# A change to a kernel

A Trainium2 kernel in raw Bass. Each change is traced through the code before it is run; then its result is given, and at the end why.

## The inputs

From the reference program:

~~~python
kernel_name = 'mk_vit_tower_d1_tok_img256_r4_5d82d7'
~~~

The reference program's inputs, by name, type and shape:

~~~text
x: float32 [64, 64, 64, 3]
L0_tok_fc0_w: float32 [3, 32]
L0_tok_fc0_b: float32 [32]
L0_tok_sw0: float32 [32, 32, 20, 20]
L0_tok_cw0: float32 [32, 32]
L0_tok_cb0: float32 [32]
L0_tok_sw1: float32 [32, 32, 20, 20]
L0_tok_cw1: float32 [32, 32]
L0_tok_cb1: float32 [32]
L0_tok_sw2: float32 [32, 32, 20, 20]
L0_tok_cw2: float32 [32, 32]
L0_tok_cb2: float32 [32]
L0_tok_sw3: float32 [32, 32, 20, 20]
L0_tok_cw3: float32 [32, 32]
L0_tok_cb3: float32 [32]
L0_tok_fc1_w: float32 [32, 64]
L0_tok_fc1_b: float32 [64]
L0_tok_fc2_w: float32 [64, 1]
L0_tok_fc2_b: float32 [1]
L0_attn_W_Q: float32 [64, 64]
L0_attn_W_K: float32 [64, 64]
L0_attn_W_V: float32 [64, 64]
L0_ffn_gate_w: float32 [64, 64]
L0_ffn_lattice_weights: float32 [64, 64, 64]
L0_ffn_out_w: float32 [64, 64]
L0_ffn_out_b: float32 [64]
L0_ffn_ln_g: float32 [64]
L0_ffn_ln_b: float32 [64]
~~~

## The kernel

This version passes the check below. Parts that the changes do not touch are left out, as marked.

~~~python
from contextlib import ExitStack
import math
import numpy as np
import concourse.bass as bass
from concourse import mybir
F32 = mybir.dt.float32
F32R = mybir.dt.float32r
ALU = mybir.AluOpType
ACT = mybir.ActivationFunctionType
AX_X = mybir.AxisListType.X
IMAGES, HH, WW = 64, 64, 64
CH = 32
MODES = 20
LAYERS = 4
PAIRS = IMAGES // 2
QUARTERS = 4
RING = 4
PAD_N = 96
MIXES = MODES // 2
MIX_STEPS = MIXES
RING_W = 3
GROUP = 16
# ... lines 23 to 25 left out
SLOT = 1024
SLOTS = 4
TOKENS = IMAGES * HH
TILES = TOKENS // 128
D = 64
# ... lines 31 to 34 left out
CT = TILES // CHUNKS
# ... lines 36 to 38 left out
def dft_constants():
    k = np.arange(MODES)
    norm = 1.0 / np.sqrt(HH * WW)
    pos = np.arange(HH)
    angle = 2 * np.pi * np.outer(pos, k) / HH
    cos, sin = np.cos(angle), np.sin(angle)
    twice = np.where(k == 0, 1.0, 2.0)
    fwd_w = np.zeros((4, 32, 2, 2, 32))
    for wh in range(2):
        w = slice(32 * wh, 32 * wh + 32)
# ... lines 49 to 55 stand in the diff
                outer, inner, r, s = 2 * ph + n // 16, n // 4 % 4, n // 2 % 2, n % 2
                a, b = (outer, inner) if parity == 0 else (inner, outer)
                h = 32 * s + 8 * a + 2 * b + r
                for kh in range(MODES):
                    at = kh // 2 * 2
                    fwd_h[parity, :, 0, n, ph, kh % 2, at] = cos[h, kh]
# ... lines 62 to 92 stand in the diff
        mask[:, e, :, e] = 1.0
    return mask.reshape(128, -1)
def attention_constants():
    f = np.float32
    gamma, scale_base = 0.96875, 512.0
    even = np.arange(0, D, 2, dtype=f)
    inv_freq = (f(1.0) / f(10000.0) ** (even / f(D))).astype(f)
    pos = np.arange(HH, dtype=f)
    ang = pos[:, None] * inv_freq[None, :]
    sin, cos = np.sin(ang), np.cos(ang)
    base = (even + f(0.4 * D)) / f(1.4 * D)
    scale = base[None, :] ** (pos[:, None] / f(scale_base))
    rope = np.zeros((128, 4, D), f)
    for k, sc in enumerate((scale, 1.0 / scale)):
        for image in range(2):
            rows = slice(image * HH, image * HH + HH)
            rope[rows, 2 * k, 0::2] = cos * sc
            rope[rows, 2 * k, 1::2] = cos * sc
            rope[rows, 2 * k + 1, 0::2] = -sin * sc
            rope[rows, 2 * k + 1, 1::2] = sin * sc
    decay = np.zeros((128, 128), f)
    for image in range(2):
        for m in range(HH):
            n = np.arange(m, HH)
            decay[image * HH + m, image * HH + n] = gamma ** (n - m)
    select = np.zeros((4, 2, EXPERTS // 4, EB // 4, 2, D), f)
    for e in range(EXPERTS // 4):
        select[:, :, e, e // 2, e % 2, :] = 1.0
    return rope.reshape(128, -1), decay, select.reshape(128, -1)
def flat(t):
    names = " ".join("abcd"[:len(t.shape) - 1])
    return t.rearrange(f"p {names} -> p ({names})") if len(t.shape) > 2 else t
# ... lines 125 to 128 left out
class Front:
    def __init__(self, ctx, nc):
        self.modes = ctx.enter_context(nc.sbuf_tensor("modes", [128, IMAGES, MODES // 2, 32], F32))
        self.space, self.at = flat(self.modes[:]), 0
# ... lines 133 to 142 left out
        self.rows = self.part(2, 512)
# ... lines 144 to 148 left out
    def part(self, *shape):
        n = math.prod(shape)
        self.at += n
# ... lines 152 to 154 left out
        return self.space[:, self.at - n:self.at].rearrange(f"p ({' '.join(names)}) -> p {' '.join(names)}", **sizes)
def store_rows(queue, front, h_dram, g, quarters=range(4)):
    queue.wait_ge(front.rows_set, g + 1)
    dst = h_dram.rearrange("(g i) (s a u r) w -> g a s i u (r w)", i=GROUP, s=2, a=4, u=2)
    for a in quarters:
        for s in range(2):
            queue.dma_start(dst[g, a, s], front.rows[a * 32:(a + 1) * 32, g % 2, s * 256:(s + 1) * 256]).then_inc(
                front.h_stored[g], 16)
def load_tokens(sp, front, h_dram, c):
    src = h_dram.rearrange("(t x) h w -> x h t w", x=2)
    tiles = slice(c * CT, (c + 1) * CT)
    for x in range(2):
        sp.dma_start(front.h[x * HH:(x + 1) * HH, tiles], src[x][:, tiles]).then_inc(front.h_in[c], 16)
def tower(nc, banks, front, ident, ident_in, k_ident, h_dram, wqkv, k_rope, k_decay, x, x_turned, fc0, fc0_t, sw, cwt, cb, fc1_w, fc1_b, fc2_w, fc2_b,
          k_fwd_w, k_fwd_h, k_inv_h, k_inv_w, k_lift_mask):
    act_dram = nc.dram_tensor("act_scratch", (PAIRS, 128, 2 * 4 * 256), F32, kind="Internal").ap()
    with ExitStack() as ctx:
        def sb(name, shape, dt=F32):
            return ctx.enter_context(nc.sbuf_tensor(name, shape, dt))
        def sem(name):
# ... lines 175 to 182 stand in the diff
        fc0_few = sb("fc0_few", [CH, IN_CH])
        first_w = sb("first_w", [128, LIFT_E, CH])
        conv_w = sb("conv_w", [128, LAYERS, CH])
        conv_b = sb("conv_b", [128, LAYERS])
        w1 = sb("w1", [128, HID])
        b1 = sb("b1", [128, 1])
# ... lines 189 to 191 left out
        mode_w = sb("mode_w", [128, RING_W, 2, MODES // 2, 2 * CH])
        act_c = sb("act_c", [128, RING, 2, 4, 256])
        xin = sb("xin", [128, 2, 2, 4, 256])
        turned_w = sb("turned_w", [128, 2, 2, 2, 512])
        turned_h = sb("turned_h", [128, 2, 2, 1024])
        modes = front.modes
        in_modes = flat(act_c[:])[:, 0:2 * QUARTERS * (MODES // 2) * 32].rearrange(
            "p (i k m) -> p i k m", i=2 * QUARTERS, m=32)
        turned_k = sb("turned_k", [128, 2, MODES * CH])
        fc0_span = flat(turned_k[0:CH])[:, 0:LIFT_E * 132]
# ... lines 202 to 209 stand in the diff
        fwd_h_in = sem("fwd_h_in")
        first_half_in = sem("first_half_in")
        few_set = {"dve": sem("few_set_dve"), "act": sem("few_set_act")}
        warm_zeroed = sem("warm_zeroed")
        lift_in = sem("lift_in")
        first_consts_in = sem("first_consts_in")
# ... lines 216 to 222 left out
        act_in = [sem(f"act_in{s}") for s in range(RING)]
        act_stored = [sem(f"act_stored{s}") for s in range(RING)]
# ... lines 225 to 238 left out
        inv_turned = sem("inv_turned")
        summed = sem("summed")
        act_set = sem("act_set")
        fc1_done = sem("fc1_done")
        unit_set = sem("unit_set")
        fc2_done = sem("fc2_done")
# ... lines 245 to 251 stand in the diff
        rest += [(b1[u * HID:(u + 1) * HID], fc1_b.rearrange("(c a) -> c a", a=1)) for u in range(2)]
        rest += [(b2[:, :], fc2_b.rearrange("(a c) -> a c", a=1).broadcast_to([128, 1]))]
        LIFT = 16 * len(lift_consts)
        REST = 16 * len(rest)
        block = ctx.enter_context(nc.Block())
        def forward(f, t):
            return QUARTERS + (f - 1) * PAIRS + t
        def after_turn(f, t):
            return (f - 1) * PAIRS + t + 1
        def after_w_turned(n, ph):
            return 2 * n + ph + 1
        def after_mix(l, u):
            return l * MIX_STEPS + u + 1
        def after_inverse(l, t):
# ... lines 266 to 273 stand in the diff
            return 16 * (l * (PAIRS // RING) + t // RING + 1)
        def mix_sums(rows, side, half):
            at = 4 - 4 * side + 2 * half
            return banks[rows, at:at + 2, :].rearrange("p b n -> p (b n)")
        def head_bank(n, a):
            return n % 2 * 3 + a
        def unit_parts(n):
            shared = slice(0, 1) if n % 2 else slice(3, 4)
            own = slice(1, 4) if n % 2 else slice(0, 3)
            return shared, own
        @block.sync
        def _(sp):
            def load_mode_w(l, pair):
# ... lines 287 to 289 left out
                sp.dma_start(flat(mode_w[:, n % RING_W]), sw[l, pair]).then_inc(mode_w_in[n % RING_W], 16)
            def load_act(l, t):
                if t >= RING:
                    last = (l, t - RING)
                    if l == LAYERS:
                        sp.wait_ge(fc1_done, 2 * (t - RING) + 2)
                else:
                    last = (l - 1, t + PAIRS - RING)
                if last[0] + 1 < LAYERS:
                    sp.wait_ge(act_turned, after_turn(last[0] + 1, last[1]))
                if last[0] < LAYERS:
                    sp.wait_ge(act_stored[t % RING], after_store(*last))
                sp.dma_start(flat(act_c[:, t % RING]), act_dram[t]).then_inc(act_in[t % RING], 16)
            sp.dma_start(flat(turned_w[:, 0, 0]), x_turned[0, :, 0:1024]).then_inc(first_half_in, 16)
            sp.dma_start(flat(fwd_w[:]), k_fwd_w).then_inc(fwd_w_in, 16)
            sp.dma_start(flat(turned_w[:, 0, 1]), x_turned[0, :, 1024:2048]).then_inc(xturned_in[0], 16)
            sp.dma_start(flat(turned_w[:, 1]), x_turned[1]).then_inc(xturned_in[1], 16)
            sp.dma_start(flat(fwd_h[:]), k_fwd_h).then_inc(fwd_h_in, 16)
            for q in range(2, QUARTERS):
                sp.wait_ge(w_done, q - 1)
                sp.dma_start(flat(turned_w[:, q % 2]), x_turned[q]).then_inc(xturned_in[q % 2], 16)
            for dst, src in rest:
                sp.dma_start(dst, src).then_inc(rest_in, 16)
# ... lines 313 to 315 left out
            for q in range(2):
                sp.dma_start(flat(xin[:, q]), x[q]).then_inc(xin_in[q], 16)
            for l in range(LAYERS):
                for pair in range(RING_W, MIXES // 2):
                    load_mode_w(l, pair)
                if l + 1 < LAYERS:
                    for pair in range(RING_W):
# ... lines 323 to 329 stand in the diff
                    if l >= 1 and t + RING < PAIRS:
                        load_act(l, t + RING)
                for t in range(RING):
                    load_act(l + 1, t)
            for t in range(RING, PAIRS):
                load_act(LAYERS, t)
                if t == RING:
                    sp.wait_ge(modes_turned, after_inverse(LAYERS - 1, PAIRS - 1))
                    sp.dma_start(front.w, wqkv).then_inc(front.front_in, 16)
                    sp.dma_start(flat(front.rope), k_rope).then_inc(front.front_in, 16)
                    sp.dma_start(front.decay, k_decay).then_inc(front.front_in, 16)
                if t >= GROUP // 2 + RING and t % (GROUP // 2) == RING:
                    store_rows(sp, front, h_dram, (t - RING) // (GROUP // 2) - 1)
                if t >= GROUP // 2 + RING and t % (GROUP // 2) == RING + 1:
                    c = (t - RING) // (GROUP // 2) - 1
                    sp.wait_ge(front.h_stored[c], H_STORES)
                    load_tokens(sp, front, h_dram, c)
        @block.tensor
        def _(pe):
            def warm_up(n):
                for _ in range(n):
                    nc.tensor.matmul(banks[:, 1, 384:512], w2_at[:, 0:128], w2_at[:, 0:128], start=True, stop=True)
            def dft_w(n):
                for wh in range(2):
                    if n == 0 and wh == 1:
                        pe.wait_ge(xturned_in[0], 16)
                    for i in range(2):
                        for p in range(4):
                            mm = nc.tensor.matmul(banks[i * 64:(i + 1) * 64, 4 + p, :],
# ... lines 359 to 361 left out
                mm.then_inc(w_done, 1)
            def dft_h(n, parity, at=0):
                for ph in range(2):
                    pe.wait_ge(w_turned, after_w_turned(n, ph))
                    for i in range(2):
                        for kwh in range(2):
                            mm = nc.tensor.matmul(banks[kwh * 64:(kwh + 1) * 64, at + i, 0:320],
                                                  fwd_h[i * 64:(i + 1) * 64, parity, ph, :],
                                                  turned_h[i * 64:(i + 1) * 64, n % 2, ph,
                                                           kwh * 320:(kwh + 1) * 320].rearrange(
                                                      "p (b c m) -> p b m c", c=CH, m=2),
                                                  start=(ph == 0), stop=(ph == 1))
                mm.then_inc(h_done, 1)
            def lift(q, e):
# ... lines 376 to 381 left out
                for b in range(4):
                    rows_b = slice(b * 32, (b + 1) * 32)
                    mm = nc.tensor.matmul(banks[rows_b, 2 + n % 2, 0:400], lift_w[rows_b, e, :],
                                          in_modes[rows_b, 2 * q:2 * q + 2, :, 0:MODES], start=True, stop=True)
                mm.then_inc(lifted, 1)
            def mix(l):
                if l == 0:
                    pe.wait_ge(lift_out, PAIRS)
                else:
                    pe.wait_ge(modes_set, forward(l, PAIRS - 1) + 1)
                for u in range(MIX_STEPS):
# ... lines 393 to 398 left out
                    for m in range(5):
                        for side in range(2):
                            for kwh in range(2):
                                to = kwh ^ side
                                rows, rows_to = slice(kwh * 64, (kwh + 1) * 64), slice(to * 64, (to + 1) * 64)
                                k, kh = u // 2 * 2 + side, u % 2 * 5 + m
                                mm = nc.tensor.matmul(mix_sums(rows_to, side, u % 2)[:, m * 128:(m + 1) * 128],
                                                      mode_w[rows, n % RING_W, side, kh, :],
                                                      modes[rows, :, k, 2 * kh:2 * kh + 2], start=True, stop=True)
                    mm.then_inc(mixed, 1)
            def inverse_h(l, t):
                pe.wait_ge(modes_turned, after_inverse(l, t))
# ... lines 411 to 428 stand in the diff
                    pe.wait_ge(xin_in[t // LIFT_E % 2], 16 * (t // (2 * LIFT_E) + 1))
                else:
                    pe.wait_ge(act_in[t % RING], after_load(l, t))
                for q in range(4):
                    for p in range(4):
                        rows_p = slice(p * 32, (p + 1) * 32)
                        w = first_w[rows_p, t % LIFT_E, :] if l == 0 else conv_w[rows_p, l, :]
                        src = xin[rows_p, t // LIFT_E % 2, :, q, :] if l == 0 else act_c[rows_p, t % RING, :, q, :]
                        nc.tensor.matmul(banks[q * 32:(q + 1) * 32, p, :], w, src, start=True, stop=False,
# ... lines 438 to 452 stand in the diff
            pe.wait_ge(fwd_w_in, 16)
            pe.wait_ge(first_half_in, 16)
            dft_w(0)
            pe.wait_ge(first_consts_in, 32)
            pe.wait_ge(fc0_cols_set, 1)
            for e in range(LIFT_E):
                mm = nc.tensor.matmul(banks[:, 3, e * CH:(e + 1) * CH], fc0_cols[:, e, :], conv_w[0:CH, 0, :],
                                      start=True, stop=True)
            mm.then_inc(first_w_filled, 1)
# ... lines 462 to 477 left out
            pe.wait_ge(rest_in, REST)
            for l in range(LAYERS):
                mix(l)
                last = l == LAYERS - 1
                inverse_h(l, 0)
                conv(l, 0)
# ... lines 484 to 491 stand in the diff
                            pe.wait_ge(w_turned, after_w_turned(forward(l + 1, j - 3), 1))
                        else:
                            pe.wait_ge(inv_turned, after_inv_turned(l, j, 1))
                        inverse_h(l, j + 1)
# ... lines 496 to 512 stand in the diff
                    ends = [forward(l + 1, PAIRS - 3 + i) for i in range(3)]
# ... lines 514 to 520 stand in the diff
                    pe.wait_ge(w_turned, after_w_turned(ends[1], 1))
                    dft_w(ends[2])
                    pe.wait_ge(modes_set, ends[0])
                    dft_h(ends[1], parity)
# ... lines 525 to 531 stand in the diff
                    if n % 2 == 0:
                        pe.wait_ge(act_in[n // 2 % RING], after_load(LAYERS, n // 2))
                    if n > 0:
                        pe.wait_ge(unit_set, 2 * (n - 1) + 1)
                    for u in range(2):
                        for a in range(4):
                            mm = nc.tensor.matmul(
                                banks[u * HID:(u + 1) * HID, head_bank(n, a), :], w1[a * CH:(a + 1) * CH, :],
                                act_c[a * CH:(a + 1) * CH, n // 2 % RING, n % 2, 2 * u:2 * u + 2, :].rearrange(
                                    "p b m -> p (b m)"), start=True, stop=True)
                    mm.then_inc(fc1_done, 1)
                if n > 1:
                    done = n - 2
                    i = done % GROUP
                    pe.wait_ge(unit_set, 2 * done + 2)
                    if i == 0 and done > 0:
                        pe.wait_ge(front.rows_set, done // GROUP)
                    for a in range(4):
                        mm = nc.tensor.matmul(banks[a * 32:(a + 1) * 32, 7, :], w2_at[:, i * 32:i * 32 + 32],
                                              unit[done % 3][:, a, :], start=(i == 0), stop=(i == GROUP - 1),
# ... lines 552 to 558 stand in the diff
            src = mix_sums(slice(0, 128), side, half)[:, 0:640].rearrange(
                "p (m i r) -> p i m r", i=IMAGES, r=2)[:, images]
            return dst, src
        @block.gpsimd
        def _(pool):
            nc.gpsimd.memset(modes[:, :, :, MODES:32], 0.0).then_inc(pads_zeroed, 1)
# ... lines 565 to 571 stand in the diff
                    src = act_c[:, t % RING].rearrange("p i q m -> p (i q m)").rearrange(
                        "p (n s w) -> p n s w", s=2, w=WW)[:, :, :, wh * 32:(wh + 1) * 32]
                    dst = turned_w[:, t % 2, wh].rearrange("p i (n c s) -> p (i n) s c", c=CH, s=2)
                    last = nc.vector.transpose(dst, src)
                last.then_inc(act_turned, 1)
            def turn_w(n):
                dve.wait_ge(w_done, n + 1)
                for ph in range(2):
                    if n >= 2 and ph == 0:
                        dve.wait_ge(h_done, n - 1)
                    src = flat(banks[:, 4 + 2 * ph:6 + 2 * ph, :]).rearrange("p (n c s) -> p c n s", c=CH, s=2)
                    dst = turned_h[:, n % 2, ph, :].rearrange("p (b c m) -> p c b m", c=CH, m=2)
                    nc.vector.transpose(dst, src).then_inc(w_turned, 1)
            def turn_h(n, dst, at=0):
                dve.wait_ge(h_done, n + 1)
                src = banks[:, at:at + 2, 0:320].rearrange("p i (k c) -> p i k c", c=CH)
                nc.vector.transpose(dst, src).then_inc(modes_set, 1)
            def turn_modes(l, t):
                if t >= 2:
                    dve.wait_ge(inv_h_done, after_inverse(l, t - 2))
                src = modes[:, 2 * t:2 * t + 2].rearrange("p i (b k) m -> p (i b) k m", k=2)
                dst = turned_k[:, t % 2, :].rearrange("p (n o k) -> p n k o", o=CH, k=2)
                nc.vector.transpose(dst, src).then_inc(modes_turned, 1)
# ... lines 595 to 604 stand in the diff
            nc.vector.memset(w2[:], 0.0)
            dve.drain().then_inc(zeroed, 1)
            dve.wait_ge(zeroed, 1)
            dve.wait_ge(first_consts_in, 32)
            nc.vector.tensor_copy(fc0_places, fc0_few[:].rearrange("c (a b k) -> c a b k", a=1, b=1).broadcast_to(
                [CH, LIFT_E, 4, IN_CH])).then_inc(fc0_cols_set, 1)
            turn_w(0)
            dve.wait_ge(lift_in, LIFT)
            nc.vector.tensor_tensor(lift_w[:], across(fc0_rows[:, :], LIFT_E), along(mask[:, :], CH),
# ... lines 614 to 619 left out
            for l in range(LAYERS):
                last = l == LAYERS - 1
# ... lines 622 to 625 left out
                nc.vector.tensor_copy(*mix_part(MIX_STEPS - 1, 1, slice(0, 4))).then_inc(few_set["dve"], 1)
# ... lines 627 to 630 left out
                nc.vector.tensor_copy(*mix_part(MIX_STEPS - 1, 1, slice(4, IMAGES))).then_inc(mix_out["dve"], 1)
# ... lines 632 to 635 left out
                for j in range(PAIRS):
                    if j + 1 < PAIRS:
                        turn_inverse(l, j + 1)
                    if j + 2 < PAIRS:
                        turn_modes(l, j + 2)
                    if last:
                        continue
# ... lines 643 to 646 left out
                    if 3 <= j < PAIRS - 1:
                        turn_h(forward(l + 1, j - 3), modes[:, 2 * (j - 3):2 * (j - 3) + 2])
                if not last:
                    turn_act(l + 1, PAIRS - 1)
                    turn_w(forward(l + 1, PAIRS - 2))
                    for t in range(PAIRS - 4, PAIRS):
                        if t == PAIRS - 2:
                            turn_w(forward(l + 1, PAIRS - 1))
                        turn_h(forward(l + 1, t), modes[:, 2 * t:2 * t + 2],
                               at=2 if t in (PAIRS - 3, PAIRS - 1) else 0)
# ... lines 657 to 661 left out
            squares = flat(turned_k[:])[:, 0:CT * D].rearrange("p (t d) -> p t d", d=D)
# ... lines 663 to 665 left out
            for g in range(IMAGES // GROUP):
# ... lines 667 to 669 left out
                nc.vector.tensor_scalar(front.rows[:, g % 2, :].rearrange("p (s r w) -> p r s w", s=2, r=4),
                                        banks[:, 7, :].rearrange("p (r s w) -> p r s w", r=4, s=2), b2[:, 0:1], None,
                                        ALU.add).then_inc(front.rows_set, 1)
                if g < IMAGES // GROUP - 1:
                    tiles = slice(g * CT, (g + 1) * CT)
# ... lines 675 to 677 left out
        @block.scalar
        def _(act):
            act.dma_start(fc0_few[:], fc0_t).then_inc(first_consts_in, 16)
            act.dma_start(flat(conv_w[:]), cwt).then_inc(first_consts_in, 16)
            for dst, src in lift_consts:
                act.dma_start(dst, src).then_inc(lift_in, 16)
            act.wait_ge(first_w_filled, 1)
            nc.scalar.copy(flat(first_w[:]), banks[:, 3, 0:LIFT_E * CH]).then_inc(first_w_set, 1)
            for n in range(PAIRS):
                act.wait_ge(lifted, n + 1)
                nc.scalar.copy(modes[:, 2 * n:2 * n + 2, :, 0:MODES],
                               banks[:, 2 + n % 2, 0:400].rearrange(
                                   "p (s k m) -> p s k m", s=2, k=MODES // 2)).then_inc(lift_out, 1)
            for l in range(LAYERS):
# ... lines 692 to 694 left out
                    act.wait_ge(mixed, after_mix(l, u))
                    nc.scalar.copy(*mix_part(u, 0)).then_inc(mix_out["act"], 1)
                act.wait_ge(mixed, after_mix(l, MIX_STEPS - 1))
                nc.scalar.copy(*mix_part(MIX_STEPS - 1, 0, slice(0, 4))).then_inc(few_set["act"], 1)
                nc.scalar.copy(*mix_part(MIX_STEPS - 1, 0, slice(4, IMAGES))).then_inc(mix_out["act"], 1)
                for t in range(PAIRS):
# ... lines 701 to 712 stand in the diff
                if n >= 3:
                    act.wait_ge(fc2_done, n - 2)
                for part in unit_parts(n):
                    at = slice(head_bank(n, part.start), head_bank(n, part.stop))
                    nc.scalar.activation(unit[n % 3][:, part, :], banks[:, at, :], ACT.Gelu,
                                         bias=b1[:, 0:1]).then_inc(unit_set, 1)
# ... lines 719 to 758 left out
EB = EXPERTS // 2
# ... lines 760 to 776 left out
PAIR_OF = expert_pairs()
def transformer(nc, slots, ident, front, h_dram, level_dram, gate_t, lattice, out_wt, out_b, ln_g, ln_b, k_select, out):
    with ExitStack() as ctx:
        def sb(name, shape, dt=F32):
            return ctx.enter_context(nc.sbuf_tensor(name, shape, dt))
        def sem(name):
            return ctx.enter_context(nc.semaphore(name))
# ... lines 784 to 798 left out
        weighted += [flat(qkv[:])[:, 2 * SLOT:3 * SLOT], flat(centred_y[:])]
        rows_of = [flat(turned[:])[:, 0:SLOT], flat(turned[:])[:, SLOT:2 * SLOT], flat(ret_t[:])[:, 0:SLOT],
                   flat(ret_t[:])[:, SLOT:2 * SLOT], flat(straight[:]), flat(crossed[:])]
# ... lines 802 to 811 left out
        sums = sb("ex_sums", [128, 2, CT])
        halves = sb("ex_halves", [128, 2, CT, 4, 2, EXPERTS // 4])
        more = sb("ex_weighted", [128, 4, SLOT])
        weighted += [more[:, b, :] for b in range(4)]
        weighted += [flat(halves[:, b]) for b in range(2)]
# ... lines 817 to 819 left out
        mixed = flat(qkv[:])[:, 0:CHUNKS * 512].rearrange("p (g n) -> p g n", n=512)
# ... lines 821 to 843 left out
        spread = [sem(f"ex_spread{half}") for half in range(2)]
# ... lines 845 to 866 left out
        block = ctx.enter_context(nc.Block())
        def tiles_of(c):
            return slice(c * CT, c * CT + CT)
        def after_weigh(N, half):
            return 2 * DVE_BLOCKS.index(N) + half + 1
        def after_weigh_pool(N):
            return POOL_BLOCKS.index(N) + 1
        @block.sync
        def _(sp):
# ... lines 876 to 882 left out
            sp.dma_start(flat(lattice_w[:]), lattice).then_inc(lattice_in, 16)
            for half in range(2):
                sp.dma_start(out_w[half * D:(half + 1) * D, :], out_wt).then_inc(weights_in, 16)
# ... lines 886 to 907 left out
        @block.tensor
        def _(pe):
# ... lines 910 to 917 left out
            def turn(s, rows, tile_of):
                for j in range(CT):
                    mm = nc.tensor.transpose(s[0:rows, j * 128:(j + 1) * 128], tile_of(j), ident[:, :])
                mm.then_inc(filled, 1)
# ... lines 922 to 924 left out
            def x_turn(c, busy=0):
                s = slot_of("x_turn", c, 0, busy)
                pe.wait_ge(normed_set, c + 1)
                turn(s, D, lambda j: normed[:, c, j, :])
            def project_qkv(c, i, busy=0):
# ... lines 930 to 932 left out
                for j in range(4):
                    at = (4 * i + j) * 128
                    mm = nc.tensor.matmul(s[:, j * 256:j * 256 + 3 * D], normed_t[:, c % 2, at:at + 128],
                                          w[:, :], start=True, stop=True)
                mm.then_inc(filled, 1)
            def qk_turn(c, q, busy=0):
                s = slot_of("qk_turn", c, q, busy)
                pe.wait_ge(roped, 2 * c + q + 1)
                turn(s, D, lambda j: turned[:, c % 2, q, j, :])
            def score(c, busy=0):
# ... lines 943 to 945 left out
                for j in range(CT):
                    at = slice(j * 128, j * 128 + 128)
                    mm = nc.tensor.matmul(s[:, at], qk_t[:, c % 2, 1, at], qk_t[:, c % 2, 0, at],
                                          start=True, stop=True)
                mm.then_inc(filled, 1)
            def attend(c, busy=0):
                s = slot_of("attend", c, 0, busy)
                wait_moved("scores", c)
                for j in range(CT):
                    mm = nc.tensor.matmul(s[:, j * D:(j + 1) * D], ret_t[:, c % 2, j, :],
                                          qkv[:, c % 2, j, 2 * D:3 * D], start=True, stop=True)
                mm.then_inc(filled, 1)
            def y_turn(c, busy=0):
# ... lines 959 to 961 left out
                turn(s, 128, lambda j: flat(y2[:, c * CT + j, :, :]))
            def gate(c, busy=0):
                s = slot_of("gate", c, 0, busy)
                wait_moved("y_turn", c)
                for j in range(CT):
                    at = (c * CT + j) * 128
                    mm = nc.tensor.matmul(s[:, j * 128:j * 128 + PAD_N], y_t[:, at:at + 128], gate_w[:, :],
                                          start=True, stop=True)
                mm.then_inc(filled, 1)
            def s_turn(c, busy=0):
                s = slot_of("s_turn", c, 0, busy)
                pe.wait_ge(halves_set, c + 1)
                turn(s, 128, lambda j: flat(halves[:, c % 2, j]))
            def level_turn(c):
                s = slot_of("level_turn", c)
                turn(s, D, lambda j: level[:, c % 2, j, :])
            def spread_half(N, half):
                i, g = DVE_BLOCKS.index(N), N // EB
                if i >= PB:
                    pe.wait_ge(weigh, 2 * (i - PB) + half + 1)
                at, r = g * SLOT + half * 512, PAIR_OF[N] // (EB // 4)
                rows = slice(r * 32, (r + 1) * 32)
                nc.tensor.matmul(slots[:, i % PB, half * 512:(half + 1) * 512],
                                 select[rows, PAIR_OF[N] % (EB // 4), :], halves_t[rows, at:at + 512],
                                 start=True, stop=True).then_inc(spread[half], 1)
            def gather(N):
# ... lines 988 to 996 left out
                for j in range(2):
                    mm = nc.tensor.matmul(slots[j * D:(j + 1) * D, SLOTS - 1, g % 2 * 512:g % 2 * 512 + 512],
                                          lattice_w[:, PAIR_OF[N], :], weighted[N % WB][:, j * 512:(j + 1) * 512],
                                          start=(n == 0), stop=(n == EB - 1))
                mm.then_inc(gathered, 1)
            def project(g):
                pe.wait_ge(mixed_out, g + 1)
                for half in range(2):
                    rows = slice(half * D, half * D + D)
                    if half == 1:
                        pe.wait_ge(projected_half, g + 1)
                    for j in range(4):
                        at = g % 2 * 512 + (4 * half + j) * D
                        mm = nc.tensor.matmul(slots[:, SLOTS - 1, at:at + D], mixed[rows, g, j * 128:(j + 1) * 128],
                                              out_w[rows, :], start=True, stop=True)
                    mm.then_inc(projected if half else projected_half, 1)
# ... lines 1013 to 1067 left out
            def spread_group(q):
                for half in range(2):
                    for N in range(q * GROUP_OF, min((q + 1) * GROUP_OF, BLOCKS)):
                        if not on_pool(N):
                            spread_half(N, half)
# ... lines 1073 to 1081 left out
        @block.vector
        def _(dve):
# ... lines 1084 to 1102 left out
            def cross(c):
# ... lines 1104 to 1108 left out
                for k in range(2):
                    nc.vector.tensor_tensor(straight[:, k], qkv[:, c % 2, :, k * D:(k + 1) * D],
                                            across(rope[:, 2 * k, :], CT), ALU.mult)
                    swapped = crossed[:, k].rearrange("p t (i r) -> p t i r", r=2)
                    pairs = qkv[:, c % 2, :, k * D:(k + 1) * D].rearrange("p t (i r) -> p t i r", r=2)
                    for r in range(2):
                        table = rope[:, 2 * k + 1, :].rearrange("p (i r) -> p i r", r=2)[:, :, r]
                        last = nc.vector.tensor_tensor(swapped[:, :, :, r], pairs[:, :, :, 1 - r],
# ... lines 1117 to 1168 left out
            def weigh_half(N, half):
                i, g = DVE_BLOCKS.index(N), N // EB
                dve.wait_ge(spread[half], i + 1)
                if half == 0 and N >= WB:
                    dve.wait_ge(gathered, N - WB + 1)
                at = g * SLOT + half * 512
                nc.vector.tensor_tensor(weighted[N % WB][:, half * 512:(half + 1) * 512],
                                        slots[:, i % PB, half * 512:(half + 1) * 512], y_t[:, at:at + 512],
                                        ALU.mult).then_inc(weigh, 1)
            def finish(g, step):
                o, stats, res = centred_o, stats_o[:], result[:, g % 2]
                if step == 0:
                    dve.wait_ge(projected, g + 1)
                    dve.wait_ge(y_shifted, g + 1)
                    at = g % 2 * 512
                    link(nc.vector.tensor_tensor(shifted_y[:, g % 2], slots[:, SLOTS - 1, at:at + 512].rearrange(
# ... lines 1185 to 1279 left out
            for N in range(BLOCKS):
                g, n = N // EB, N % EB
                if not on_pool(N):
                    for half in range(2):
                        weigh_half(N, half)
# ... lines 1285 to 1288 left out
        @block.scalar
        def _(act):
            def move(stage, c, i, dst, cols=slice(0, SLOT), rows=128):
                act.wait_ge(filled, FRONT.filled_at(stage, c, i))
                s = slots[0:rows, FRONT.slot(stage, c, i), cols]
# ... lines 1294 to 1297 left out
                nc.scalar.copy(dst, s).then_inc(moved["act"], 1)
# ... lines 1299 to 1301 left out
            def move_x(c):
                move("x_turn", c, 0, normed_t[:, c % 2, :], rows=D)
            def move_qkv(c, i):
                move("qkv", c, i, qkv[:, c % 2, 4 * i:4 * i + 4, :])
            def move_qk(c, q):
                move("qk_turn", c, q, qk_t[:, c % 2, q, :], rows=D)
# ... lines 1308 to 1322 left out
            def move_level(c):
                if c >= 2:
                    act.wait_ge(level_stored[c - 2], 16)
                move("level_turn", c, 0, level_t[:, c % 2, :], rows=D)
            def round_select():
                act.wait_ge(select_in, 16)
                nc.scalar.copy(flat(select[:]), select_raw[:]).then_inc(select_set, 1)
# ... lines 1330 to 1416 left out
        @block.gpsimd
# ... lines 1418 to 1441 left out
def build(nc, x, x_turned, fc0, fc0_t, sw, cwt, cb, fc1_w, fc1_b, fc2_w, fc2_b, wqkv, gate_t, lattice,
          out_wt, out_b, ln_g, ln_b, k_fwd_w, k_fwd_h, k_inv_h, k_inv_w, k_lift_mask,
          k_rope, k_decay, k_select,
          k_ident, out):
    h_dram = nc.dram_tensor("h_scratch", (IMAGES, HH, WW), F32, kind="Internal").ap()
    level_dram = nc.dram_tensor("level_scratch", (EXPERTS, TOKENS), F32, kind="Internal").ap()
    with (
        nc.psum_tensor("slots", [128, SLOTS, SLOT], F32) as slots,
        nc.sbuf_tensor("ident", [128, 128], F32) as ident,
        nc.semaphore("ident_in") as ident_in,
        ExitStack() as ctx,
    ):
        banks = slots[:].rearrange("p s n -> p (s n)").rearrange("p (b n) -> p b n", n=512)
        front = Front(ctx, nc)
        tower(nc, banks, front, ident, ident_in, k_ident, h_dram, wqkv, k_rope, k_decay, x, x_turned, fc0, fc0_t, sw, cwt, cb, fc1_w, fc1_b, fc2_w, fc2_b,
              k_fwd_w, k_fwd_h, k_inv_h, k_inv_w, k_lift_mask)
        transformer(nc, slots, ident, front, h_dram, level_dram, gate_t, lattice, out_wt, out_b, ln_g, ln_b, k_select, out)
def kernel(**inputs):
# ... lines 1460 to 1465 left out
    half = MODES // 2
    sw = _np.stack([f[f"{t}sw{n}"] for n in range(LAYERS)]).reshape(LAYERS, CH, CH, half, 2, 2, half)
    sw = sw.transpose(0, 5, 4, 1, 6, 3, 2)
    paired = _np.zeros(sw.shape[:6] + (2, CH), _np.float32)
    for khh in range(2):
        paired[:, :, khh, :, :, :, khh] = sw[:, :, khh]
    x = _np.concatenate([f["x"], _np.ones((IMAGES, HH, WW, 1), _np.float32)], axis=3)
    folded = x.reshape(QUARTERS, LIFT_E, 2, 2, 4, 4, 2, WW, IN_CH)
    fc0 = _np.concatenate([f[t + "fc0_w"], f[t + "fc0_b"][None, :]], axis=0)
    wq, wk = f["L0_attn_W_Q"], f["L0_attn_W_K"]
    fwd_w, fwd_h, inv_h, inv_w = dft_constants()
    rope, decay, select = attention_constants()
    arrays = {
        "x": folded.transpose(0, 4, 1, 8, 2, 5, 6, 3, 7).reshape(QUARTERS, 128, 2 * 4 * 256),
        "x_turned": folded.reshape(QUARTERS, LIFT_E, 2, 2, 4, 4, 2, 2, 32, IN_CH).transpose(
            0, 4, 8, 7, 2, 5, 6, 1, 9, 3).reshape(QUARTERS, 128, 2 * 2 * 512),
        "fc0": _np.tile(fc0, (128 // IN_CH, 1)), "fc0_t": fc0.T,
        "sw": paired.reshape(LAYERS, 128, half // 2, 2 * half * 2 * CH).transpose(0, 2, 1, 3),
        "cwt": _np.tile(_np.stack([f[f"{t}cw{n}"].T for n in range(LAYERS)], axis=1).reshape(CH, -1), (4, 1)),
        "cb": _np.stack([f[f"{t}cb{n}"] for n in range(LAYERS)], axis=1),
# ... lines 1486 to 1488 left out
        "gate_t": f["L0_ffn_gate_w"].T,
        "lattice": f["L0_ffn_lattice_weights"].reshape(EXPERTS // 2, 2, D, D).transpose(
            1, 2, 0, 3).reshape(128, -1),
        "out_wt": f["L0_ffn_out_w"].T, "out_b": f["L0_ffn_out_b"],
        "ln_g": f["L0_ffn_ln_g"], "ln_b": f["L0_ffn_ln_b"],
        "k_fwd_w": fwd_w, "k_fwd_h": fwd_h, "k_inv_h": inv_h, "k_inv_w": inv_w, "k_lift_mask": lift_mask(),
# ... lines 1495 to 1501 left out
    out = nc.dram_tensor("out_0_dram", (IMAGES, HH, WW), _mybir.dt.float32, kind="ExternalOutput").ap()
# ... lines 1503 to 1505 left out
~~~

## The check

Each version is built for the chip and then run in the instruction-level simulator with its race detector on. The run must end, and the outputs must be finite and agree with the reference within bounds. A version can fail by a data race, a semaphore race, a deadlock, NaN or inf, wrong values, a read of memory that it has not written, or a refusal by the build. The simulator fills memory that was never written with NaN and refuses most reads of bytes that still belong to an earlier tile.

## Change 1, to the kernel above

~~~diff
--- before.py
+++ after.py
@@ -49,7 +49,7 @@
         fwd_w[:, :, wh, 0, :MODES] = norm * twice * cos[w]
         fwd_w[:, :, wh, 1, :MODES] = -norm * twice * sin[w]
     fwd_h = np.zeros((2, 2, 2, 32, 2, 2, 32))
-    inv_h = np.zeros((2, 2, 2, 32, 2, 32))
+    inv_h = np.zeros((2, 2, 2, 32, 2, 2, 32))
     for parity in range(2):
         for ph in range(2):
             for n in range(32):
@@ -62,31 +62,30 @@
                     fwd_h[parity, :, 0, n, ph, kh % 2, at + 1] = -sin[h, kh]
                     fwd_h[parity, :, 1, n, ph, kh % 2, at] = sin[h, kh]
                     fwd_h[parity, :, 1, n, ph, kh % 2, at + 1] = cos[h, kh]
-        for n in range(32):
-            outer, inner, r = n // 8, n // 2 % 4, n % 2
-            a, b = (outer, inner) if parity == 0 else (inner, outer)
-            h = 8 * a + 2 * b + r
-            for kh in range(MODES):
-                at = kh // 2 * 2
-                inv_h[parity, :, kh % 2, at, 0, n] = cos[h, kh]
-                inv_h[parity, :, kh % 2, at, 1, n] = sin[h, kh]
-                inv_h[parity, :, kh % 2, at + 1, 0, n] = -sin[h, kh]
-                inv_h[parity, :, kh % 2, at + 1, 1, n] = cos[h, kh]
+        for p in range(4):
+            for n in range(32):
+                half, s, q, r = n // 16, n // 8 % 2, n // 2 % 4, n % 2
+                if p // 2 != half:
+                    continue
+                a, b = (p, q) if parity == 0 else (q, p)
+                h = 32 * s + 8 * a + 2 * b + r
+                for kh in range(MODES):
+                    at = kh // 2 * 2
+                    inv_h[parity, :, kh % 2, at, p % 2, 0, n] = cos[h, kh]
+                    inv_h[parity, :, kh % 2, at, p % 2, 1, n] = sin[h, kh]
+                    inv_h[parity, :, kh % 2, at + 1, p % 2, 0, n] = -sin[h, kh]
+                    inv_h[parity, :, kh % 2, at + 1, p % 2, 1, n] = cos[h, kh]
     kw = np.arange(MODES)
     place, kwh = kw % MIXES, kw // MIXES
     places = 16 * (kwh ^ place % 2) + place
-    inv_w = np.zeros((2, 2, 2, 32, 2, WW))
-    for swapped in range(2):
-        for block in range(2):
-            for s in range(2):
-                sign = -1.0 if s * (block ^ swapped) else 1.0
-                inv_w[swapped, block, 0, places, s] = sign * norm * cos.T
-                inv_w[swapped, block, 1, places, s] = -sign * norm * sin.T
+    inv_w = np.zeros((2, 2, 32, WW))
+    inv_w[:, 0, places] = norm * cos.T
+    inv_w[:, 1, places] = -norm * sin.T
     f32 = np.float32
     return (fwd_w.reshape(128, -1).astype(f32),
             fwd_h.reshape(2, 128, -1).transpose(1, 0, 2).reshape(128, -1).astype(f32),
             inv_h.reshape(2, 128, -1).transpose(1, 0, 2).reshape(128, -1).astype(f32),
-            inv_w.reshape(2, 128, -1).transpose(1, 0, 2).reshape(128, -1).astype(f32))
+            inv_w.reshape(128, -1).astype(f32))
 def lift_mask():
     mask = np.zeros((4, LIFT_E, IN_CH, LIFT_E), np.float32)
     for e in range(LIFT_E):
@@ -175,8 +174,8 @@
             return ctx.enter_context(nc.semaphore(name))
         fwd_w = sb("fwd_w", [128, 2, 64])
         fwd_h = sb("fwd_h", [128, 2, 2, 64])
-        inv_h = sb("inv_h", [128, 2, 64])
-        inv_w = sb("inv_w", [128, 2, 128])
+        inv_h = sb("inv_h", [128, 2, 128])
+        inv_w = sb("inv_w", [128, WW])
         lift_w = sb("lift_w", [128, LIFT_E, CH])
         mask = sb("lift_mask", [128, LIFT_E])
         fc0_rows = sb("fc0_rows", [128, CH])
@@ -202,8 +201,8 @@
         fc0_cols = fc0_span[:, 0:LIFT_E * 128].rearrange("c (e n) -> c e n", n=128)
         fc0_places = fc0_span.rearrange("c (e n) -> c e n", n=132)[:, :, 0:128].rearrange(
             "c e (p m) -> c e p m", p=4)[:, :, :, 0:IN_CH]
-        inv_out = sb("inv_out", [128, 2, 2, 4, 4, CH, 2])
-        unit = [inv_out[:, b].rearrange("p i a b o r -> p (i a b o r)").rearrange("p (a n) -> p a n", a=4)
+        inv_out = sb("inv_out", [128, 2, 2, 2, 2, 4, CH, 2])
+        unit = [inv_out[:, b].rearrange("p i a s b o r -> p (i a s b o r)").rearrange("p (a n) -> p a n", a=4)
                 for b in range(2)]
         unit += [flat(xin[:, 0]).rearrange("p (a n) -> p a n", a=4)]
         fwd_w_in = sem("fwd_w_in")
@@ -245,7 +244,7 @@
         chain = sem("head_chain")
         w2_set = sem("w2_set")
         lift_consts = [(mask[:, :], k_lift_mask), (fc0_rows[:, :], fc0)]
-        rest = [(flat(inv_h[:]), k_inv_h), (flat(inv_w[:]), k_inv_w)]
+        rest = [(flat(inv_h[:]), k_inv_h), (inv_w[:, :], k_inv_w)]
         rest += [(conv_b[p * CH:(p + 1) * CH], cb) for p in range(4)]
         rest += [(w1[p * CH:(p + 1) * CH], fc1_w) for p in range(4)]
         rest += [(w2[u * HID:(u + 1) * HID, u:u + 1], fc2_w) for u in range(2)]
@@ -266,8 +265,8 @@
             return l * PAIRS + t + 1
         def after_inv_turned(l, t, i):
             return l * (2 * PAIRS) + 2 * t + i + 1
-        def after_out(l, t, p):
-            return (l * PAIRS + t) * 4 + p + 1
+        def after_out(l, t, two):
+            return (l * PAIRS + t) * 2 + two + 1
         def after_load(l, t):
             return 16 * ((l - 1) * (PAIRS // RING) + t // RING + 1)
         def after_store(l, t):
@@ -323,7 +322,7 @@
                         load_mode_w(l + 1, pair)
                 for t in range(PAIRS):
                     if l == 0 and t % LIFT_E == LIFT_E - 1:
-                        sp.wait_ge(summed, after_out(0, t, 3))
+                        sp.wait_ge(summed, after_out(0, t, 1))
                     if l == 0 and t % LIFT_E == LIFT_E - 1 and t // LIFT_E + 2 < QUARTERS:
                         q = t // LIFT_E + 2
                         sp.dma_start(flat(xin[:, q % 2]), x[q]).then_inc(xin_in[q % 2], 16)
@@ -411,18 +410,18 @@
                 if t == 0:
                     pe.wait_ge(mix_out["act"], after_mix(l, MIX_STEPS - 1))
                 for i in range(2):
-                    for kwh in range(2):
-                        for khh in range(2):
-                            b, half = 2 * kwh + khh, khh ^ i
-                            mm = nc.tensor.matmul(banks[half * 64:(half + 1) * 64, 4 + 2 * i + kwh, 0:320],
-                                                  inv_h[b * 32:(b + 1) * 32, l % 2, :],
-                                                  turned_k[b * 32:(b + 1) * 32, t % 2, i * 320:(i + 1) * 320],
+                    for s in range(2):
+                        for kwh in range(2):
+                            rows = slice(kwh * 64, (kwh + 1) * 64)
+                            mm = nc.tensor.matmul(banks[s * 64:(s + 1) * 64, 4 + 2 * i + kwh, 0:320],
+                                                  inv_h[rows, l % 2, s * 64:(s + 1) * 64],
+                                                  turned_k[rows, t % 2, i * 320:(i + 1) * 320],
                                                   start=True, stop=True)
                 mm.then_inc(inv_h_done, 1)
             def conv(l, t):
                 if t > 0:
                     pe.wait_ge(inv_turned, after_inv_turned(l, t, 1))
-                    pe.wait_ge(act_set, after_out(l, t - 1, 3))
+                    pe.wait_ge(act_set, after_out(l, t - 1, 1))
                 else:
                     pe.wait_ge(mix_out["dve"], after_mix(l, MIX_STEPS - 1))
                 if l == 0:
@@ -438,15 +437,19 @@
                                          skip_group_check=True)
             def keep_busy(n, b):
                 for _ in range(n):
-                    nc.tensor.matmul(banks[:, b, 384:512], inv_w[:, 0, :], inv_w[:, 0, :], start=True, stop=True)
-            def inverse_w(l, t, p):
+                    nc.tensor.matmul(banks[:, b, 384:512], inv_h[:, 0, :], inv_h[:, 0, :], start=True, stop=True)
+            def inverse_w(l, t, two):
                 for i in range(2):
                     for r in range(2):
-                        at = i * 256 + r * 128
-                        mm = nc.tensor.matmul(
-                            banks[:, p, at:at + 128],
-                            inv_out[:, t % 2, i, p, :, :, r].rearrange("p b o -> p (b o)"),
-                            inv_w[:, i, :], start=False, stop=True, skip_group_check=True)
+                        for s in range(2):
+                            for half in range(2):
+                                for odd in range(2):
+                                    rows, at = slice(odd * 64, (odd + 1) * 64), i * 256 + r * 128 + s * 64
+                                    mm = nc.tensor.matmul(
+                                        banks[half * 64:(half + 1) * 64, 2 * two + odd, at:at + 64],
+                                        inv_out[rows, t % 2, i, two, s, 2 * half:2 * half + 2, :, r].rearrange(
+                                            "p b o -> p (b o)"),
+                                        inv_w[rows, :], start=False, stop=True, skip_group_check=True)
                 mm.then_inc(summed, 1)
             pe.wait_ge(warm_zeroed, 1)
             warm_up(7)
@@ -484,8 +487,7 @@
                 pe.wait_ge(inv_turned, after_inv_turned(l, 0, 1))
                 inverse_w(l, 0, 0)
                 inverse_h(l, 1)
-                for p in range(1, 4):
-                    inverse_w(l, 0, p)
+                inverse_w(l, 0, 1)
                 for j in range(1, PAIRS):
                     if j + 1 < PAIRS:
                         if j >= 3 and not last:
@@ -496,17 +498,15 @@
                     if j >= 4 and not last:
                         pe.wait_ge(modes_set, forward(l + 1, j - 4) + 1)
                     conv(l, j)
-                    for p in range(2):
-                        inverse_w(l, j, p)
+                    inverse_w(l, j, 0)
                     if j >= 2 and not last:
                         pe.wait_ge(act_turned, after_turn(l + 1, j - 2))
                         if j + 1 < PAIRS:
                             pe.wait_ge(inv_turned, after_inv_turned(l, j + 1, 1))
                         dft_w(forward(l + 1, j - 2))
-                    for p in range(2, 4):
-                        inverse_w(l, j, p)
+                    inverse_w(l, j, 1)
                     if j >= 3 and not last:
-                        pe.wait_ge(act_set, after_out(l, j, 1))
+                        pe.wait_ge(act_set, after_out(l, j, 0))
                         dft_h(forward(l + 1, j - 3), (l + 1) % 2)
                 if not last:
                     parity = (l + 1) % 2
@@ -514,7 +514,7 @@
                     pe.wait_ge(act_turned, after_turn(l + 1, PAIRS - 2))
                     pe.wait_ge(w_turned, after_w_turned(ends[0], 1))
                     dft_w(ends[1])
-                    pe.wait_ge(act_set, after_out(l, PAIRS - 1, 3))
+                    pe.wait_ge(act_set, after_out(l, PAIRS - 1, 1))
                     keep_busy(4, 3)
                     dft_h(ends[0], parity, at=2)
                     pe.wait_ge(act_turned, after_turn(l + 1, PAIRS - 1))
@@ -525,7 +525,7 @@
                     pe.wait_ge(modes_set, ends[0] + 1)
                     dft_h(ends[2], parity, at=2)
                     keep_busy(2, 4)
-            pe.wait_ge(act_set, after_out(LAYERS - 1, PAIRS - 1, 3))
+            pe.wait_ge(act_set, after_out(LAYERS - 1, PAIRS - 1, 1))
             pe.wait_ge(w2_set, 1)
             for n in range(IMAGES + 2):
                 if n < IMAGES:
@@ -552,7 +552,7 @@
                                               skip_group_check=True)
                     mm.then_inc(fc2_done, 1)
             for _ in range(4):
-                nc.tensor.matmul(banks[:, 0, 0:128], inv_w[:, 0, :], inv_w[:, 0, :], start=True, stop=True)
+                nc.tensor.matmul(banks[:, 0, 0:128], inv_h[:, 0, :], inv_h[:, 0, :], start=True, stop=True)
         def mix_part(u, side, images=slice(0, IMAGES)):
             k, half = u // 2 * 2 + side, u % 2
             dst = modes[:, images, k, half * 10:half * 10 + 10].rearrange("p i (m r) -> p i m r", r=2)
@@ -565,7 +565,7 @@
         @block.vector
         def _(dve):
             def turn_act(f, t):
-                dve.wait_ge(act_set, after_out(f - 1, t, 3))
+                dve.wait_ge(act_set, after_out(f - 1, t, 1))
                 if t >= 2:
                     dve.wait_ge(w_done, forward(f, t - 2) + 1)
                 for wh in range(2):
@@ -595,10 +595,10 @@
             def turn_inverse(l, t):
                 dve.wait_ge(inv_h_done, after_inverse(l, t))
                 if t >= 2:
-                    dve.wait_ge(summed, after_out(l, t - 2, 3))
+                    dve.wait_ge(summed, after_out(l, t - 2, 1))
                 for i in range(2):
                     src = flat(banks[:, 4 + 2 * i:6 + 2 * i, :]).rearrange("p (n o k) -> p o n k", o=CH, k=2)
-                    dst = inv_out[:, t % 2, i].rearrange("p a b o r -> p o (a b) r")
+                    dst = inv_out[:, t % 2, i].rearrange("p a s b o r -> p o (a s b) r")
                     nc.vector.transpose(dst, src).then_inc(inv_turned, 1)
             nc.vector.memset(w2_at[:], 0.0).then_inc(warm_zeroed, 1)
             nc.vector.memset(fc0_span, 0.0)
@@ -701,12 +701,13 @@
                     if l == 0 and t >= RING:
                         act.wait_ge(act_turned, after_turn(1, t - RING))
                         act.wait_ge(act_stored[t % RING], after_store(0, t - RING))
-                    for p in range(4):
-                        act.wait_ge(summed, after_out(l, t, p))
-                        nc.scalar.activation(act_c[:, t % RING, :, p, :],
-                                             banks[:, p, :].rearrange("p (i m) -> p i m", i=2), ACT.Gelu,
+                    for two in range(2):
+                        at = slice(2 * two, 2 * two + 2)
+                        act.wait_ge(summed, after_out(l, t, two))
+                        nc.scalar.activation(act_c[:, t % RING, :, at, :].rearrange("p i q m -> p q i m"),
+                                             banks[:, at, :].rearrange("p q (i m) -> p q i m", i=2), ACT.Gelu,
                                              bias=conv_b[:, l:l + 1]).then_inc(act_set, 1)
-                    act.wait_ge(act_set, after_out(l, t, 3))
+                    act.wait_ge(act_set, after_out(l, t, 1))
                     act.dma_start(act_dram[t], flat(act_c[:, t % RING])).then_inc(act_stored[t % RING], 16)
             for n in range(IMAGES):
                 act.wait_ge(fc1_done, n + 1)
~~~

### Trace

1. The diff in order.
   - `inv_h` host table becomes `(2,2,2,32,2,2,32)`, filled per p.
   - `inv_w` host table becomes `(2,2,32,WW)`.
   - SBUF `inv_h` is `[128,2,128]` and `inv_w` is `[128,64]`.
   - `inv_out` splits its middle axes into a, s, b, and `unit` is renamed to match.
   - The `rest` DMA for `inv_w` changes its destination view.
   - `after_out` counts 2 per t instead of 4. The sp, pe, dve and act waits follow.
   - `inverse_h` uses 64-row operands into banks 4..7.
   - `keep_busy` and the tail matmuls read `inv_h`.
   - `inverse_w(l,t,two)` uses 64x64 tiles into banks `2*two+odd`.
   - PE loop calls shrink. `turn_inverse` changes its destination view. The ScalarE Gelu covers two banks.

2. Tables. The `inv_h` row is kwh*64 + khh*32 + at. The column is (p%2)*64 + reim*32 + n, with n = half*16 + s*8 + q*2 + r and p = 2*half + p%2. For n=0, p=0 and p=1 are filled; for n=31, p=2 and p=3. All 128 columns are filled. h = 32s+8a+2b+r keeps the parity swap. The old table used the sign (-1)^kh for s=1; cos and sin at h+32 give that sign directly. Flat width is 256 on both host and SBUF. `inv_w[:, 0, places]` has shape (2,20,64) and takes `cos.T` (20,64) by broadcast. Widths agree.

3. `inverse_h`. For i=0, s=0, kwh=0: rows 0-63, output partitions 0-63, bank 4. For kwh=1: rows 64-127, bank 5. For s=1 the outputs are partitions 64-127. The last is i=1, s=1, kwh=1: bank 7. K=64 sums khh=0 and 1 inside one matmul, replacing the later sum over halves. Is one bank shared by two row tiles here? Bank 4+2i+kwh belongs to row tile kwh alone, so no.

4. `turn_inverse`. The source inner 32 is (n k) = 16*kwh + place, matching `places`. The destination `(a s b) r` has strides 512, 256, 64 and 1 in elements; a, s, b merge to 16 at stride 64. Index n = a*16+s*8+b*2+r matches step 2. Unwritten bank columns 320:512 meet zero rows of `inv_w`; earlier `dft_w` writes all 512 columns of banks 4..7 before the first `inverse_h`, so they are finite.

5. `inverse_w` values. For two=0, odd=1, half=1, s=1, r=0, i=0: stationary is rows 64-127, b=2..3, giving (b o)=64 columns at stride 2. Output is partitions 64-127, bank 1, columns 64:128. That is p=1, partitions 32b+o, column s*64+w, the old layout. p = 2*two+odd equals the table's p. The 32 matmuls per call cover two banks of 128x512. Values are right.

6. Counts. `summed` gets 2 per t: t=0 gives 1 and 2, l=0 t=31 gives 64, the last of l=3 gives 256. `act_set` gets one per Gelu, also 2 per t. `after_out(l,t,1)` means both. `dft_h` into banks 0,1 waits `after_out(l,j,0)`, after the Gelu has read both banks. `conv` waits for `after_out(l,t-1,1)`, covering banks 0..3. The sp xin reload waits on `summed` for all of t. Each printed user is converted.

7. Gelu operand: banks `[p, 2, 2, 256]` and act_c with q moved forward, three free dims each. Both are 1024 elements. ScalarE reads PSUM and the head already reads several banks at once. `conv_b` is one bias per partition, unchanged by bank. PE meanwhile writes banks 2,3 or 4..7, disjoint from banks 0,1. Clean.

8. SBUF: `inv_h` gains 512 bytes and `inv_w` loses 768. `unit` still has 2048 elements per b. `keep_busy` and the tail read `inv_h` `[128,128]` after `pe.wait_ge(rest_in, REST)`, so the bytes are written.

9. Can two TensorE writes from different row tiles meet in one bank and quadrant? Within `inverse_w`, odd=0 (rows 0-63) owns bank 2*two and odd=1 (rows 64-127) owns bank 2*two+1: disjoint. The writer before it is `conv`: row tile p (rows 32p..32p+31) writes `banks[q*32:(q+1)*32, p, :]`.
   - Bank 0: conv rows 0-31, inverse_w rows 0-63, overlapping.
   - Bank 1: conv rows 32-63, inverse_w rows 64-127, disjoint row tiles.
   - Bank 2: conv rows 64-95, inverse_w rows 0-63, disjoint.
   - Bank 3: conv rows 96-127, inverse_w rows 64-127, overlapping.

   The old `inverse_w` had K=128, overlapping every conv tile.

10. Is there a wait between them? In `conv(l, j)` no matmul has `then_inc`. The next line is `inverse_w(l, j, 0)`. For t=0, the wait between is `inv_turned`, which says nothing of conv. So no completion of conv p=1 is ever awaited before the second matmul of `inverse_w`, which adds into bank 1, partitions 0-63. PSUM in the Trainium skill says different row tiles may not access one bank at the same time, that hardware does not restrict it, and that software must synchronise them; queue order is not enough for row tiles. The kernel's `project` is built that way: between halves on rows 0-63 and 64-127 in one bank it places `pe.wait_ge(projected_half, g + 1)`.

11. Does program order close it? TensorE in the Trainium skill states matmuls start and end in program order, and the odd=0 matmul shares rows 32-63 with conv p=1. This puts one short matmul between the pair at bank 1, so a real overlap is narrow. It orders starts and ends, but tiles of distinct row groups run concurrently about 4 ns apart, and no semaphore covers the pair. Bank 2 has at least 32 matmuls between but still no awaited completion.

12. Everything arithmetic closes: tables, views, counts and the Gelu reads. What stays open is the unsynchronised same-bank pair, conv row tile 1 against `inverse_w` row tile 64-127 in bank 1, and likewise bank 2. It occurs at every t in every layer from the first `inverse_w(0, 0, 0)`. The forecast is a PSUM conflict reported there, with a real chance that the intermediate matmul and in-order completion are accepted.

Verdict before the run: it fails with a data race (chance of passing: 46 in 100).

### Result

The version passed the check. It also gave the right result on a Trainium2 chip.

## Why change 1 passed

A near version failed with a data race:

~~~text
PsumBankConflict: PSUM bank conflict (core 0): PE WRITE(slots) and the earlier PE WRITE(slots) both use PSUM bank 1, partitions 0-31, and nothing orders them: the earlier instruction is PE instruction #478 and engine PE is only synchronized with PE instructions through #448. PSUM collision: two Tensor Engine matmuls from different row tiles (stationary operands at SBUF partitions 64 and 0, tiling mode 64x64) write the same PSUM bank quadrant (partitions 0-63 and 0-63) without ordering. The PE array runs different row tiles of one tiling mode concurrently; on trn2 this is NRT error 1004 (PSUM_COLLISION) at 4 or more fp32 columns per matmul and silently wrong sums at 1-2 columns.
[cut]
~~~

From that version to this one:

~~~diff
--- before.py
+++ after.py
@@ -63,15 +63,17 @@
                     fwd_h[parity, :, 1, n, ph, kh % 2, at] = sin[h, kh]
                     fwd_h[parity, :, 1, n, ph, kh % 2, at + 1] = cos[h, kh]
-        for n in range(32):
-            outer, inner, r = n // 8, n // 2 % 4, n % 2
-            a, b = (outer, inner) if parity == 0 else (inner, outer)
-            for s in range(2):
+        for p in range(4):
+            for n in range(32):
+                half, s, q, r = n // 16, n // 8 % 2, n // 2 % 4, n % 2
+                if p // 2 != half:
+                    continue
+                a, b = (p, q) if parity == 0 else (q, p)
                 h = 32 * s + 8 * a + 2 * b + r
                 for kh in range(MODES):
                     at = kh // 2 * 2
-                    inv_h[parity, :, kh % 2, at, s, 0, n] = cos[h, kh]
-                    inv_h[parity, :, kh % 2, at, s, 1, n] = sin[h, kh]
-                    inv_h[parity, :, kh % 2, at + 1, s, 0, n] = -sin[h, kh]
-                    inv_h[parity, :, kh % 2, at + 1, s, 1, n] = cos[h, kh]
+                    inv_h[parity, :, kh % 2, at, p % 2, 0, n] = cos[h, kh]
+                    inv_h[parity, :, kh % 2, at, p % 2, 1, n] = sin[h, kh]
+                    inv_h[parity, :, kh % 2, at + 1, p % 2, 0, n] = -sin[h, kh]
+                    inv_h[parity, :, kh % 2, at + 1, p % 2, 1, n] = cos[h, kh]
     kw = np.arange(MODES)
     place, kwh = kw % MIXES, kw // MIXES
@@ -200,6 +202,6 @@
         fc0_places = fc0_span.rearrange("c (e n) -> c e n", n=132)[:, :, 0:128].rearrange(
             "c e (p m) -> c e p m", p=4)[:, :, :, 0:IN_CH]
-        inv_out = sb("inv_out", [128, 2, 2, 4, 4, CH, 2])
-        unit = [inv_out[:, b].rearrange("p i a b o r -> p (i a b o r)").rearrange("p (a n) -> p a n", a=4)
+        inv_out = sb("inv_out", [128, 2, 2, 2, 2, 4, CH, 2])
+        unit = [inv_out[:, b].rearrange("p i a s b o r -> p (i a s b o r)").rearrange("p (a n) -> p a n", a=4)
                 for b in range(2)]
         unit += [flat(xin[:, 0]).rearrange("p (a n) -> p a n", a=4)]
@@ -438,14 +440,13 @@
                     nc.tensor.matmul(banks[:, b, 384:512], inv_h[:, 0, :], inv_h[:, 0, :], start=True, stop=True)
             def inverse_w(l, t, two):
-                for turn in range(2):
-                    for i in range(2):
-                        for r in range(2):
+                for i in range(2):
+                    for r in range(2):
+                        for s in range(2):
                             for half in range(2):
-                                for s in range(2):
-                                    p, at = 2 * two + (s ^ turn), i * 256 + r * 128 + s * 64
-                                    rows = slice(s * 64, (s + 1) * 64)
+                                for odd in range(2):
+                                    rows, at = slice(odd * 64, (odd + 1) * 64), i * 256 + r * 128 + s * 64
                                     mm = nc.tensor.matmul(
-                                        banks[half * 64:(half + 1) * 64, p, at:at + 64],
-                                        inv_out[rows, t % 2, i, p, 2 * half:2 * half + 2, :, r].rearrange(
+                                        banks[half * 64:(half + 1) * 64, 2 * two + odd, at:at + 64],
+                                        inv_out[rows, t % 2, i, two, s, 2 * half:2 * half + 2, :, r].rearrange(
                                             "p b o -> p (b o)"),
                                         inv_w[rows, :], start=False, stop=True, skip_group_check=True)
@@ -598,5 +599,5 @@
                 for i in range(2):
                     src = flat(banks[:, 4 + 2 * i:6 + 2 * i, :]).rearrange("p (n o k) -> p o n k", o=CH, k=2)
-                    dst = inv_out[:, t % 2, i].rearrange("p a b o r -> p o (a b) r")
+                    dst = inv_out[:, t % 2, i].rearrange("p a s b o r -> p o (a s b) r")
                     nc.vector.transpose(dst, src).then_inc(inv_turned, 1)
             nc.vector.memset(w2_at[:], 0.0).then_inc(warm_zeroed, 1)
~~~

The place that could most easily break is `inverse_w`. It now issues 64-row matmuls on two row tiles, with no wait between them. The line that keeps it right is `banks[half * 64:(half + 1) * 64, 2 * two + odd, at:at + 64]` together with `rows = slice(odd * 64, (odd + 1) * 64)`. Rows 0-63 write only the even bank and rows 64-127 only the odd one. `inverse_h` does the same with `4 + 2 * i + kwh`, and `dft_h` with `at + i`.

The near version used `p = 2 * two + (s ^ turn)` with rows from `s`. For `two = 0`, bank 1 takes rows 64-127 at turn 0 and rows 0-63 at turn 1. The message names bank 1, stationary partitions 64 and 0, and mode 64x64; that turn boundary is the likely pair. The new `inv_h` table puts `p % 2` on the partition half and moves `s` into the free axis of `inv_out`. One row tile then holds both `s` values for its bank.

The deciding rule is in the message and in the PSUM skill page: different row tiles "of one tiling mode" must not write one bank and quadrant unordered. `conv` runs 32x32 tiles and `inverse_w` 64x64, so that pair is outside it. The chip run also gave the right result.

The trace in hindsight. Step 10 went wrong: "different row tiles may not access one bank at the same time". It applied the tiling rule to `conv` against `inverse_w` without comparing modes. The PSUM page's measured case is limited to "one tiling mode". The printed shapes differ: `rows_p` and `q * 32` give 32x32, while `odd * 64` and `half * 64` give 64x64. Its analogy with `project` does not carry over, since both halves there use 64 rows and 128 output columns, one mode.

Step 11 miscounted. The last `conv` write to bank 1 in partitions 0-63 is q=1, p=1. Ten more `conv` matmuls follow, then one of `inverse_w`, so 11 stand between, not one.

Step 9 did establish the separation by `odd` that decides the case, but the later steps set it aside. The trace checked a wait of `dft_h` but not its row tiles, though it is another 64x64 writer of banks 0 to 3; its `at + i` gives the same pairing of row tile and bank parity.

To carry over. When a change splits matmuls into row tiles, list for each PSUM bank and quadrant the row tile and tiling mode of each unordered TensorE writer. The measured collision is between different row tiles of one mode.
